# A change to a kernel

A Trainium2 kernel in raw Bass. Each change is traced through the code before it is run; then its result is given, and at the end why.

## The inputs

The reference program's inputs, by name, type and shape:

~~~text
x: float32 [128, 64, 128]
adj: float32 [128, 64, 64]
L0_gnn_W1: float32 [128, 64]
L0_gnn_b1: float32 [128]
L0_gnn_W2: float32 [128, 128]
L0_gnn_b2: float32 [128]
L0_gnn_Wa: float32 [128, 128]
L0_gnn_Wd1: float32 [128, 128]
L0_gnn_bd1: float32 [128]
L0_gnn_Wd2: float32 [128, 128]
L0_gnn_bd2: float32 [128]
L1_gnn_W: float32 [128, 128]
L1_gnn_b_lin: float32 [128]
L1_gnn_att_w1: float32 [128, 256]
L1_gnn_att_b1: float32 [128]
L1_gnn_att_w2: float32 [1, 128]
L1_gnn_att_b2: float32 [1]
L1_gnn_mlp_w1: float32 [128, 256]
L1_gnn_mlp_b1: float32 [128]
L1_gnn_mlp_w2: float32 [128, 128]
L1_gnn_mlp_b2: float32 [128]
L2_gnn_W: float32 [128, 128]
L2_gnn_b: float32 [128]
L3_gnn_W_msg: float32 [256, 128]
L3_gnn_W_upd: float32 [256, 128]
~~~

## The kernel

This version passes the check below. Parts that the changes do not touch are left out, as marked.

~~~python
from contextlib import ExitStack
import concourse.bass as bass
import numpy as np
from concourse import mybir
F32 = mybir.dt.float32
I32 = mybir.dt.int32
ALU = mybir.AluOpType
ACT = mybir.ActivationFunctionType
AX = mybir.AxisListType.X
P = 128
GRAPHS, NODES = 128, 64
NG = 64
CUTOFF = 5.0
TILES = GRAPHS // 2
PAIRS = NODES * NODES
BANK = 512
BLOCK = 16
BLOCKS = NODES // BLOCK
GT = 8
GROUPS = TILES // GT
GB = GT * P // BANK
CHAINS = 8 // (2 * GB)
# ... lines 23 to 29 stand in the diff
SMALL_SQ = 1.0 / 64
LN_EPS = 1e-5
class Chain:
    def __init__(self, nc, sem, name):
        self.nc, self.sem, self.done = nc, sem(name), 0
        self.signals = {kind: sem(name + "_" + kind) for kind in ("load", "late", "store", "side")}
# ... lines 36 to 38 left out
    def put(self, engine, emit, kind=None, at=0, first=None):
        at += self.done
        for s, count in [(self.sem, at)] * bool(at) + [(self.signals[k], n) for k, n in first]:
            engine.wait_ge(s, count)
        if kind is None:
            emit().then_inc(self.sem, 1)
        else:
            emit(self.signals[kind])
    def step(self, engine, emit):
        first, self.first = self.first, []
        if self.steps is None:
            self.put(engine, emit, first=first)
# ... lines 51 to 54 left out
    def beside(self, kind, engine, emit, signals):
        if self.steps is None:
            self.put(engine, emit, kind, first=self.first)
        else:
            self.steps.append((engine, emit, kind, self.count, self.first))
        self.signalled[kind] += signals
    def side(self, engine, emit, after=False):
        kept = self.first
        if after:
            self.through("side")
        self.beside("side", engine, lambda s: emit().then_inc(s, 1), 1)
        self.first = kept
    def transfer(self, kind, pairs):
        self.beside(kind, self.nc.sync, lambda s: [self.nc.sync.dma_start(dst, src).then_inc(s, 16)
                                                   for dst, src in pairs], 16 * len(pairs))
# ... lines 70 to 72 left out
        before = dict(self.signalled)
# ... lines 74 to 79 left out
def loop_together(turns, chains, body):
    for turn in range(turns):
        lists = [c.write(body, turn, n) for n, c in enumerate(chains)]
        for steps in zip(*lists):
            for c, (engine, emit, kind, at, first) in zip(chains, steps):
                c.put(engine, emit, kind, at, first)
# ... lines 86 to 89 left out
def build(nc, t, out):
    V, A, PE, GP, SP = nc.vector, nc.scalar, nc.tensor, nc.gpsimd, nc.sync
    ctx = ExitStack()
    with ctx:
        def sem(name):
            return ctx.enter_context(nc.semaphore(name))
        def sb(name, shape, dt=F32, where=ctx):
            return where.enter_context(nc.sbuf_tensor(name, shape, dt))
        def dram(name, shape):
            return nc.dram_tensor(name, shape, F32, kind="Internal").ap()
        PS = ctx.enter_context(nc.psum_tensor("PS", [P, 8, BANK], F32))
        def tiles(ap):
            return ap.rearrange("(t p) d -> p t d", p=P)
        x_in = tiles(t["x"].rearrange("b n d -> (b n) d"))
        x_out = tiles(out.rearrange("b n d -> (b n) d"))
        adj_pairs = t["adj"].rearrange("b i j -> b (i j)")
# ... lines 106 to 111 stand in the diff
        own_d = dram("own_d", [GRAPHS, BLOCKS, 2, BLOCK, P])
        att_d = dram("att_d", [GRAPHS * NODES, NODES])
        chains = [Chain(nc, sem, f"chain_{n}") for n in range(CHAINS)]
        cur = [chains[0], 0]
        def v(emit): cur[0].step(V, emit)
        def a(emit): cur[0].step(A, emit)
        def pe(emit): cur[0].step(PE, emit)
        def gp(emit): cur[0].step(GP, emit)
        def together(body):
            def one(turn, n):
                cur[0], cur[1] = chains[n], n
                body(turn * CHAINS + n, n)
            loop_together(GROUPS // CHAINS, chains, one)
            cur[0], cur[1] = chains[0], 0
            for c in chains:
                c.through("side")
                if c.signalled["store"]:
                    c.through("store")
                c.step(SP, lambda: SP.nop())
        def load(pairs):
            cur[0].transfer("load", pairs)
            cur[0].through("load")
        def store(pairs): cur[0].transfer("store", pairs)
        def stored(): cur[0].through("store")
        def beside(): cur[0].through("side")
        def const(name, shape):
            return sb(name, shape)
        W = {n: const("w_" + n, [P, P]) for n in
             ("WaT", "W2T", "Wd1T", "Wd2T", "WT", "Wm1LT", "Wm1RT", "Wm2T", "Wg", "Wmsg_s", "Wmsg_r", "Wub", "WsT", "WrT")}
        WrlT = const("WrlT", [P, 2 * P])
        W3 = const("W3", [P, 3 * P])
# ... lines 143 to 159 stand in the diff
                                    base=0, pattern=[[-1, P]], channel_multiplier=1))
        gp(lambda: GP.memset(ones[:], 1.0))
        gp(lambda: GP.memset(big[:, TILES * P:], 0.0))
        gp(lambda: GP.memset(w2sel[:], 0.0))
# ... lines 164 to 167 left out
        def across(ap):
            return ap.rearrange("(o n) -> o n", o=1).broadcast_to([P, ap.shape[0]])
        load([
            (W["WaT"][:], t["WaT"]), (W["W2T"][:], t["W2T"]), (W["Wd1T"][:], t["Wd1T"]),
            (W["Wd2T"][:], t["Wd2T"]), (W["WT"][:], t["WT"]), (W["Wm2T"][:], t["Wm2T"]),
            (W["Wm1LT"][:], t["Wm1T"][0:P, :]), (W["Wm1RT"][:], t["Wm1T"][P:2 * P, :]),
            (W["Wg"][:], t["L2_gnn_W"]),
            (W["Wmsg_s"][:], t["L3_gnn_W_msg"][0:P, :]), (W["Wmsg_r"][:], t["L3_gnn_W_msg"][P:2 * P, :]),
            (W["Wub"][:], t["L3_gnn_W_upd"][P:2 * P, :]), (W3[:, P:2 * P], t["L3_gnn_W_upd"][0:P, :]),
            (WrlT[:, 0:P], t["WattT"][P:2 * P, :]), (WrlT[:, P:2 * P], t["WattT"][0:P, :]),
            (W1two[0:NG, :], t["W1T"]), (W1two[NG:P, :], t["W1T"]),
            (cols["b1"][:], column(t["L0_gnn_b1"])), (cols["b2"][:], column(t["L0_gnn_b2"])),
            (cols["bd1"][:], column(t["L0_gnn_bd1"])), (cols["att_b1"][:], column(t["L1_gnn_att_b1"])),
            (cols["mlp_b1"][:], column(t["L1_gnn_mlp_b1"])),
            (cols["att_w2"][:], t["L1_gnn_att_w2"].rearrange("o p -> p o")),
            (cols["att_b2"][:], across(t["L1_gnn_att_b2"])),
            (rows["bd2"][:], across(t["L0_gnn_bd2"])), (rows["hb"][:], across(t["L1_gnn_b_lin"])),
            (rows["mlp_b2"][:], across(t["L1_gnn_mlp_b2"])), (rows["L2_b"][:], across(t["L2_gnn_b"])),
        ])
# ... lines 187 to 199 stand in the diff
        v(lambda: V.tensor_copy(W["WsT"][:], PS[:, 0, 0:P]))
        v(lambda: V.tensor_copy(W["WrT"][:], PS[:, 1, 0:P]))
        v(lambda: V.memset(tmpc[:], -LN2))
        pe(lambda: PE.matmul(PS[:, 2, 0:8], W["W2T"][:], tmpc[:], start=True, stop=True))
        v(lambda: V.tensor_tensor(cols["b2l"][:], cols["b2"][:], PS[:, 2, 0:1], ALU.add))
        pe(lambda: PE.matmul(PS[:, 0, 0:P], W["WsT"][:], W["Wub"][:], start=True, stop=True))
# ... lines 206 to 211 stand in the diff
            else:
                v(lambda: V.tensor_scalar(o, i, s1, s2, op0, op1))
        def tt(o, x, y, op):
            v(lambda: V.tensor_tensor(o, x, y, op))
        def stt(o, x, s, y, op0, op1):
            v(lambda: V.scalar_tensor_tensor(o, x, s, y, op0, op1))
        def recip(o, i):
            v(lambda: V.reciprocal(o, i))
        def act(o, i, f, scale=1.0, bias=0.0):
            a(lambda: A.activation(o, i, f, bias=bias, scale=scale))
        def rsum(o, i):
            v(lambda: V.tensor_reduce(o, i, AX, ALU.add))
        def series(o, q):
            ts(o, q, 1.0 / 11, ALU.mult)
            for d in (9, 7, 5, 3):
                stt(o, o, 1.0 / d, q, ALU.add, ALU.mult)
            ts(o, o, 1.0, ALU.add)
        def artanh_over(o, q, z, ratio, m, w):
            act(w, ratio, ACT.Ln)
            ts(m, z, 0.1, ALU.max)
            recip(m, m)
            stt(w, w, 0.5, m, ALU.mult, ALU.mult)
            series(o, q)
            tt(w, w, o, ALU.subtract)
            ts(m, q, SMALL_SQ, ALU.is_ge)
            tt(w, w, m, ALU.mult)
            tt(o, o, w, ALU.add)
        def artanh(o, z, q, ratio, m, w):
            ts(m, z, -1.0, ALU.mult, 1.0, ALU.add)
            recip(m, m)
            stt(ratio, z, 1.0, m, ALU.add, ALU.mult)
            tt(q, z, z, ALU.mult)
            artanh_over(o, q, z, ratio, m, w)
            tt(o, o, z, ALU.mult)
        with ExitStack() as c0:
            sq = sb("sq0", [P, P], where=c0)
            tt(sq[:], rows["hb"][:], rows["hb"][:], ALU.mult)
            rsum(tmpc[:, 0:1], sq[:])
            act(tmpc[:, 1:2], tmpc[:, 0:1], ACT.Sqrt)
            ts(tmpc[:, 1:2], tmpc[:, 1:2], MIN_NORM, ALU.max)
            recip(tmpc[:, 2:3], tmpc[:, 1:2])
            act(tmpc[:, 3:4], tmpc[:, 1:2], ACT.Tanh)
            ts(tmpc[:, 3:4], tmpc[:, 3:4], MAX_NORM, ALU.min)
            tt(tmpc[:, 3:4], tmpc[:, 3:4], tmpc[:, 2:3], ALU.mult)
# ... lines 256 to 261 stand in the diff
        def bc(col):
            return col.unsqueeze(2).broadcast_to([P, GT, P])
        def brow(row):
            return row[:].unsqueeze(1).broadcast_to([P, GT, P])
        def flat(buf):
            return buf[:].rearrange("p t d -> p (t d)")
        def S(n):
            return smalls[cur[1]][:, n, :]
        def place(n, width=P):
            first = (2 * cur[1] + n) * GB
# ... lines 272 to 291 stand in the diff
                    last = PE.transpose(to[:, k, :], SRC[:, k, :], ident[:])
                return last
# ... lines 294 to 303 stand in the diff
                for c in range(GB):
                    for n, (w, cols_of) in enumerate(parts):
                        last = PE.matmul(to[:, c * BANK:(c + 1) * BANK], w, cols_of(c),
                                         start=n == 0, stop=n == len(parts) - 1)
                return last
            if beside:
                cur[0].side(PE, go, after=True)
            else:
# ... lines 312 to 334 stand in the diff
            return [[sb(f"{n}{tag}{c}", [P, GT, width], where=where) for n in names] for c in range(CHAINS)]
        with ExitStack() as c1:
# ... lines 337 to 344 stand in the diff
                cur[0].side(A, lambda: A.activation(rf, sums, ACT.Copy), after=True)
            for c in chains:
                c.side(SP, lambda: SP.nop())
            for c in chains[1:]:
# ... lines 349 to 352 left out
        yT = sb("yT", [P, TILES * P])
        with ExitStack() as c2:
            filter_stage(nc, c2, PS, adj_pairs, adj_sq, rfT, yT, W1two, W["W2T"], cols)
        nc.all_engine_barrier()
        U = big[:, 0:TILES * NODES].rearrange("p (t j) -> p t j", j=NODES)
        VT = big[:, TILES * NODES:2 * TILES * NODES].rearrange("p (t j) -> p t j", j=NODES)
# ... lines 359 to 393 stand in the diff
                ts(S(6), S(6), MIN_NORM, ALU.max)
                ts(S(7), S(5), ONE_LESS, ALU.min)
                artanh(S(8), S(7), S(9), S(10), S(11), S(12))
                recip(S(13), S(5))
                recip(S(14), S(6))
                tt(S(8), S(8), S(13), ALU.mult)
                tt(S(8), S(8), S(6), ALU.mult)
                act(S(8), S(8), ACT.Tanh)
                ts(S(8), S(8), MAX_NORM, ALU.min)
# ... lines 403 to 410 stand in the diff
                ts(S(17), S(17), MIN_NORM, ALU.max)
# ... lines 412 to 432 stand in the diff
                tt(S(23), S(22), x2, ALU.add)
                tt(S(23), x2_1, S(23), ALU.subtract)
                tt(S(24), x2, x2, ALU.mult)
                tt(S(24), S(24), S(22), ALU.add)
                recip(S(24), S(24))
                tt(S(23), S(23), S(24), ALU.mult)
                tt(S(24), S(23), S(23), ALU.mult)
                tt(S(24), S(24), x2, ALU.mult)
                series(S(25), S(24))
                tt(S(25), S(25), S(23), ALU.mult)
                tt(S(25), S(25), x2_1, ALU.mult)
# ... lines 444 to 455 stand in the diff
                    for k in range(GT):
                        for b in range(2):
                            ri = slice(b * NODES, (b + 1) * NODES)
                            cj = slice(k * NODES, (k + 1) * NODES)
                            PE.matmul(PS[ri, first, cj], HT[:, k, ri], HT[:, k, ri], start=True, stop=True)
                            last = PE.matmul(PS[ri, first + 1, cj], ones[:], MX[:, k, ri], start=True, stop=True)
                    return last
                pe(dots)
                G = PS[:, first, 0:GT * NODES].rearrange("p (t j) -> p t j", j=NODES)
                Y2 = PS[:, first + 1, 0:GT * NODES].rearrange("p (t j) -> p t j", j=NODES)
                def of_i(col):
# ... lines 467 to 498 stand in the diff
        with ExitStack() as c4:
            attend_stage(nc, c4, PS, hw_d, own_d, att_d, U, VT, jmask, imask, w2sel, cols)
# ... lines 501 to 507 stand in the diff
            nc.all_engine_barrier()
            def two_blocks(buf):
# ... lines 510 to 535 stand in the diff
                act(ST[:], sup, ACT.Copy)
                side(UU[:], UU[:], brow(rows["mlp_b2"]), ALU.add)
                wide(1, [(W["Wm1LT"][:], half(SQ)), (W["Wm1RT"][:], half(ST))])
                act(flat(ST), columns(1), ACT.Silu, bias=cols["mlp_b1"][:])
# ... lines 540 to 550 stand in the diff
                recip(S(6), S(6))
                tt(S(6), S(6), S(5), ALU.mult)
                act(S(6), S(6), ACT.Tanh)
                recip(S(7), S(5))
# ... lines 555 to 577 stand in the diff
                ts(S(14), S(14), MAX_NORM, ALU.mult, 1.0, ALU.min)
                tt(S(15), S(13), S(14), ALU.mult)
                ts(S(15), S(15), MIN_NORM, ALU.max)
                ts(S(16), S(15), ONE_LESS, ALU.min)
                artanh(S(17), S(16), S(18), S(19), S(20), S(21))
# ... lines 583 to 629 stand in the diff
CHUNK = 1024
QUARTERS = PAIRS // CHUNK
N_CHUNKS = TILES * 2 * QUARTERS
HALF = PAIRS // 2
H_BUFS, GATE_BUFS, PR_BUFS = 6, 3, 2
# ... lines 635 to 638 left out
G_BUFS = 3
def filter_stage(nc, own, PS, adj_pairs, adj_sq, rfT, yT, W1two, W2T, cols):
    V, A, PE, GP, SP = nc.vector, nc.scalar, nc.tensor, nc.gpsimd, nc.sync
    def sem(name):
        return own.enter_context(nc.semaphore(name))
    def sb(name, shape):
        return own.enter_context(nc.sbuf_tensor(name, shape, F32))
    G = [sb(f"f_gauss{n}", [P, PAIRS]) for n in range(G_BUFS)]
    A2 = [[sb(f"f_sq{h}{b}", [P, HALF]) for b in range(2)] for h in range(2)]
    H = [sb(f"f_h{n}", [P, CHUNK]) for n in range(H_BUFS)]
# ... lines 649 to 660 left out
    def sp_program():
# ... lines 662 to 668 left out
        def load_squares(tile, h, b):
# ... lines 670 to 672 left out
            SP.dma_start(A2[h][b][:], row.broadcast_to([P, HALF])).then_inc(s_sq[h][b], 16)
# ... lines 674 to 681 left out
    def act_program():
        def half_of(tile, h):
            return G[tile % G_BUFS][:, h * HALF:(h + 1) * HALF]
        def squares(tile, h):
            if h == 0:
                A.wait_ge(s_adj[tile % G_BUFS], (tile // G_BUFS + 1) * 32)
            A.activation(half_of(tile, h), half_of(tile, h), ACT.Square, bias=cols["off"][:]).then_inc(s_diff, 1)
        def gauss(tile):
            for h in range(2):
                A.wait_ge(s_diff, 2 * tile + h + 1)
                A.activation(half_of(tile, h), half_of(tile, h), ACT.Exp, scale=COEFF).then_inc(s_gauss, 1)
# ... lines 693 to 695 left out
        for c in range(N_CHUNKS):
            tile, q, b = place(c)
            A.wait_ge(s_pre, c + 1)
            if c >= H_BUFS:
                A.wait_ge(s_post, c - H_BUFS + 1)
            A.activation(H[c % H_BUFS][:], pre(b), ACT.Softplus, bias=cols["b1"][:]).then_inc(s_ssp, 1)
# ... lines 702 to 706 left out
    def pe_program():
        def filters(tile, q):
            PE.wait_ge(s_gauss, 2 * tile + q // 2 + 1)
            if tile or q:
                PE.wait_ge(s_ssp, tile * 8 + 2 * q)
            for n in range(2):
                for b in range(2):
                    r = slice(b * NG, (b + 1) * NG)
                    last = PE.matmul(PS[:, 2 * b + n, :], W1two[r, :],
                                     G[tile % G_BUFS][r, q * CHUNK + n * BANK:q * CHUNK + (n + 1) * BANK],
                                     start=True, stop=True)
                    if n == 1:
                        last.then_inc(s_pre, 1)
        def messages(c):
            PE.wait_ge(s_ssp, c + 1)
            if c >= 2:
                PE.wait_ge(s_prod, c - 1)
            for n in range(2):
                last = PE.matmul(PS[:, 4 + 2 * (c % 2) + n, :], W2T[:], H[c % H_BUFS][:, n * BANK:(n + 1) * BANK],
                                 start=True, stop=True)
            last.then_inc(s_post, 1)
# ... lines 728 to 740 left out
    def gp_program():
        for c in range(N_CHUNKS):
# ... lines 743 to 749 left out
            squares = A2[h][b][:, (q % 2) * CHUNK:(q % 2 + 1) * CHUNK]
            GP.tensor_tensor(by_pair(GATE[c % GATE_BUFS][:]), rf, by_pair(squares), ALU.mult).then_inc(s_gate, 1)
    def dve_program():
        def total(c):
            tile, q, b = place(c)
            first = tile * P + b * NODES + q * (CHUNK // NODES)
            V.wait_ge(s_prod, c + 1)
            V.tensor_reduce(yT[:, first:first + CHUNK // NODES], by_pair(PR[c % PR_BUFS][:]), AX,
                            ALU.add).then_inc(s_sum, 1)
        for c in range(N_CHUNKS):
            V.wait_ge(s_post, c + 1)
            V.wait_ge(s_gate, c + 1)
            if c >= PR_BUFS:
                V.wait_ge(s_sum, c - PR_BUFS + 1)
            V.scalar_tensor_tensor(PR[c % PR_BUFS][:], post(c), cols["b2l"][:], GATE[c % GATE_BUFS][:],
                                   ALU.add, ALU.mult).then_inc(s_prod, 1)
# ... lines 766 to 773 left out
DT = 8
# ... lines 775 to 778 left out
def attend_stage(nc, own, PS, hw_d, own_d, att_d, U, VT, jmask, imask, w2sel, cols):
    V, A, PE, GP, SP = nc.vector, nc.scalar, nc.tensor, nc.gpsimd, nc.sync
    def sem(name):
        return own.enter_context(nc.semaphore(name))
    def sb(name, shape):
        return own.enter_context(nc.sbuf_tensor(name, shape, F32))
    HW = [sb(f"a_hw{n}", [P, P]) for n in range(2)]
    OWN = [sb(f"a_own{n}", [P, BLOCKS, P]) for n in range(2)]
    USRC = sb("a_u", [P, TILES, BLOCKS, NODES // 2])
    VD = [sb(f"a_vd{n}", [P, TILE_PAIRS]) for n in range(2)]
    UD = [sb(f"a_ud{n}", [P, TILE_PAIRS]) for n in range(2)]
    SI = [sb(f"a_silu{n}", [P, CHUNK]) for n in range(SI_BUFS)]
    ATT = [sb(f"a_att{n}", [P, BANK]) for n in range(2)]
    Z = 7
# ... lines 793 to 801 left out
    def sp_program():
# ... lines 803 to 810 left out
        def load_rows(tile):
            before(SP, s_pair, (tile - 1) * 8)
            n = tile % 2
            SP.dma_start(HW[n][:], hw_d[tile * P:(tile + 1) * P, :]).then_inc(s_rows[n], 16)
# ... lines 815 to 817 left out
        def store_att(g):
            SP.wait_ge(s_tanh, g + 1)
            for c in range(4):
                b, j = c // 2, c % 2
                for i in range(BLOCKS):
                    rows = 32 * c + DT * i
# ... lines 824 to 849 left out
    def dve_program():
        for tile in range(TILES):
# ... lines 852 to 854 left out
            V.tensor_tensor(VD[n][:].rearrange("p (i m) -> p i m", m=32),
                            VT[:, tile, :].unsqueeze(2).broadcast_to(shape),
                            jmask[:].unsqueeze(1).broadcast_to(shape), ALU.mult).then_inc(s_vd, 1)
    def pe_program():
        def bank(s, c):
            return PS[:, 2 * ((2 * s + c // 2) % SLOTS) + c % 2, :]
        def inputs(s):
            n = s // 4 % 2
            if s % 4 == 0:
                tile = s // 4
                PE.wait_ge(s_rows[n], (tile // 2 + 1) * 5 * 16)
                PE.wait_ge(s_vd, tile + 1)
                PE.wait_ge(s_ud, tile + 1)
# ... lines 868 to 873 left out
            for c in range(4):
                r = rows_of(c)
                last = PE.matmul(bank(s, c), OWN[n][r, s % BLOCKS, :], UD[n][r, part], start=False, stop=True)
                if c % 2:
                    last.then_inc(s_pair, 1)
        def dots(s):
# ... lines 880 to 883 left out
            PE.wait_ge(s_silu, 2 * s + 2)
            for c in range(4):
                last = PE.matmul(PS[32 * c:32 * c + 32, Z, :], w2sel[:, 32 - lane:64 - lane],
                                 SI[(2 * s + c // 2) % SI_BUFS][:, c % 2 * BANK:(c % 2 + 1) * BANK],
                                 start=head, stop=True, skip_group_check=True)
            last.then_inc(s_dot, 1)
# ... lines 890 to 894 left out
    def act_program():
        def attention(g):
            A.wait_ge(s_dot, (g + 1) * 4 * DT)
            before(A, s_out[g % 2], g // 2 * 16 * 16)
            A.activation(ATT[g % 2][:], PS[:, Z, :], ACT.Tanh, scale=0.5, bias=cols["att_b2"][:]).then_inc(s_tanh, 1)
        for p in range(2 * SETS):
            slot = 2 * (p % SLOTS)
            A.wait_ge(s_pair, p + 1)
            before(A, s_dot, (p - SI_BUFS) // 2 + 1)
            A.activation(SI[p % SI_BUFS][:], PS[:, slot:slot + 2, :].rearrange("p b n -> p (b n)"), ACT.Silu,
                         bias=cols["att_b1"][:]).then_inc(s_silu, 1)
# ... lines 906 to 936 left out
~~~

## The check

Each version is built for the chip and then run in the instruction-level simulator with its race detector on. The run must end, and the outputs must be finite and agree with the reference within bounds. A version can fail by a data race, a semaphore race, a deadlock, NaN or inf, wrong values, a read of memory that it has not written, or a refusal by the build. The simulator fills memory that was never written with NaN and refuses most reads of bytes that still belong to an earlier tile.

## Change 1, to the kernel above

~~~diff
--- before.py
+++ after.py
@@ -23,7 +23,6 @@
 LN2 = float(np.log(2.0))
 OFFSETS = np.linspace(0.0, CUTOFF, NG, dtype=np.float32)
 COEFF = float(np.float32(-0.5) / ((OFFSETS[1] - OFFSETS[0]) * (OFFSETS[1] - OFFSETS[0])))
-EXP_CAP = 2.0 ** 60
 MIN_NORM = 1e-15
 MAX_NORM = 1.0 - 0.004
 ONE_LESS = 1.0 - 1e-7
@@ -106,6 +105,7 @@
         adj_rows = tiles(t["adj"].rearrange("b i j -> (b i) j"))
         adjT_rows = tiles(t["adjT"].rearrange("b j i -> (b j) i"))
         adj_sq = dram("adj_sq", [GRAPHS, PAIRS])
+        xc_d = dram("xc_d", [GRAPHS * NODES, P])
         x1_d = dram("x1_d", [GRAPHS * NODES, P])
         h_d = dram("h_d", [GRAPHS * NODES, P])
         hw_d = dram("hw_d", [GRAPHS * NODES, P])
@@ -143,17 +143,18 @@
         W1two = const("W1two", [P, P])
         w2sel = const("w2sel", [P, 64])
         cols = {n: const("c_" + n, [P, 1]) for n in
-                ("b1", "b2", "b2l", "bd1", "bd1l", "att_b1", "mlp_b1", "att_w2", "att_b2", "off", "hb2")}
+                ("b1", "b2", "b2l", "bd1", "att_b1", "mlp_b1", "att_w2", "att_b2", "off", "hb2", "wd2m", "bd2m", "wh")}
         rows = {n: const("r_" + n, [P, P]) for n in ("bd2", "hb", "mlp_b2", "L2_b")}
         ident = const("ident", [P, P])
+        same = const("same", [P, NODES])
         ones = const("ones", [P, NODES])
         big = sb("big", [P, TILES * P + NODES])
         rfT = big
         x2_all = const("x2_all", [P, TILES])
+        mean_all = const("mean_all", [P, TILES])
         cs_all = const("cs_all", [P, TILES])
         smalls = [const(f"small{n}", [P, 30, GT]) for n in range(CHAINS)]
         tmpc = const("tmpc", [P, 8])
-        half_col = const("half_col", [P, 1])
         off_i = sb("off_i", [P, 1], I32)
         gp(lambda: GP.memset(ident[:], 0.0))
         gp(lambda: GP.affine_select(out=ident[:], in_=ident[:], compare_op=ALU.not_equal, fill=1.0,
@@ -187,13 +188,13 @@
         jmask, imask = const("jmask", [P, P // 4]), const("imask", [P, BLOCK])
         v(lambda: V.tensor_reduce(jmask[:], ident[:].rearrange("p (b j) -> p j b", b=4), AX, ALU.add))
         v(lambda: V.tensor_reduce(imask[:], ident[:].rearrange("p (b i) -> p i b", i=BLOCK), AX, ALU.add))
+        v(lambda: V.tensor_tensor(same[:], ident[:, 0:NODES], ident[:, NODES:P], ALU.add))
         early = ExitStack()
         ad = sb("ad", [P, PAIRS], where=early)
         chains[0].transfer("late", [(ad[:], adj_pairs)])
         v(lambda: V.tensor_copy(w2sel[:, 32:33], cols["att_w2"][:]))
         v(lambda: V.tensor_copy(cols["off"][:], off_i[:]))
         v(lambda: V.tensor_scalar(cols["off"][:], cols["off"][:], -CUTOFF, 1.0 / (NG - 1), ALU.mult, ALU.mult))
-        v(lambda: V.tensor_scalar(cols["bd1l"][:], cols["bd1"][:], -LN2, None, ALU.add))
         v(lambda: V.tensor_scalar(cols["att_b2"][:], cols["att_b2"][:], 0.5, None, ALU.mult))
         pe(lambda: PE.transpose(PS[:, 0, 0:P], W["Wmsg_s"][:], ident[:]))
         pe(lambda: PE.transpose(PS[:, 1, 0:P], W["Wmsg_r"][:], ident[:]))
@@ -206,6 +207,9 @@
         pe(lambda: PE.matmul(PS[:, 1, 0:P], W["WrT"][:], W["Wub"][:], start=True, stop=True))
         v(lambda: V.tensor_copy(W3[:, 0:P], PS[:, 0, 0:P]))
         v(lambda: V.tensor_copy(W3[:, 2 * P:3 * P], PS[:, 1, 0:P]))
+        v(lambda: V.memset(W["WsT"][:], -LN2))
+        pe(lambda: PE.matmul(PS[:, 3, 0:P], W["WsT"][:], W["Wd2T"][:], start=True, stop=True))
+        v(lambda: V.tensor_tensor(rows["bd2"][:], rows["bd2"][:], PS[:, 3, 0:P], ALU.add))
         def ts(o, i, s1, op0, s2=None, op1=None):
             if op1 is None:
                 v(lambda: V.tensor_scalar(o, i, s1, None, op0))
@@ -256,6 +260,12 @@
             ts(rows["hb"][:], rows["hb"][:], tmpc[:, 3:4], ALU.mult)
             tt(sq[:], rows["hb"][:], rows["hb"][:], ALU.mult)
             rsum(cols["hb2"][:], sq[:])
+            tt(sq[:], W["WT"][:], rows["hb"][:], ALU.mult)
+            rsum(cols["wh"][:], sq[:])
+            for mean, full in ((cols["wd2m"], W["Wd2T"]), (cols["bd2m"], rows["bd2"])):
+                rsum(mean[:], full[:])
+                ts(mean[:], mean[:], 1.0 / P, ALU.mult)
+                ts(full[:], full[:], mean[:], ALU.subtract)
             chains[0].through("late")
             tt(ad[:], ad[:], ad[:], ALU.mult)
             store([(adj_sq, ad[:])])
@@ -272,20 +282,29 @@
             return PS[:, first:first + GB * width // P, :].rearrange("p b (t d) -> p (b t) d", d=width)
         def columns(n):
             return place(n).rearrange("p t d -> p (t d)")
-        def norm_relu(X, XC, SQ, H, extra=None, read_beside=False):
+        def centred(X, XC):
             rsum(S(0), X[:])
             ts(S(0), S(0), 1.0 / P, ALU.mult)
             tt(XC[:], X[:], bc(S(0)), ALU.subtract)
-            squares(S(1), XC, SQ)
-            ts(S(1), S(1), 1.0 / P, ALU.mult, LN_EPS, ALU.add)
-            act(S(1), S(1), ACT.Sqrt)
-            recip(S(1), S(1))
-            if extra is not None:
-                tt(S(1), S(1), extra, ALU.mult)
-            if read_beside:
-                beside()
-            stt(H[:], XC[:], 0.0, bc(S(1)), ALU.max, ALU.mult)
-        def turn_tiles(SRC, n, DST, beside=False):
+        def over_deviation(o, sums):
+            ts(o, sums, 1.0 / P, ALU.mult, LN_EPS, ALU.add)
+            act(o, o, ACT.Sqrt)
+            recip(o, o)
+        def each_tile(emit):
+            v(lambda: [emit(k) for k in range(GT)][-1])
+        def dot_rows(o, x, y, out, least=None):
+            s, op = (1.0, ALU.mult) if least is None else (least, ALU.max)
+            each_tile(lambda k: V.scalar_tensor_tensor(out[:, k, :], x[:, k, :], s, y[:, k, :], op, ALU.mult,
+                                                       accum_out=o[:, k:k + 1]))
+        def scaled_sum(out, x, scale, y, sums=None):
+            each_tile(lambda k: V.scalar_tensor_tensor(out[:, k, :], x[:, k, :], scale[:, k:k + 1], y[:, k, :],
+                                                       ALU.mult, ALU.add,
+                                                       accum_out=None if sums is None else sums[:, k:k + 1]))
+        def spread(o, X, SQ, mean):
+            minus = mean
+            a(lambda: [A.activation(SQ[:, k, :], X[:, k, :], ACT.Square, bias=minus[:, k:k + 1],
+                                    accum_out=o[:, k:k + 1]) for k in range(GT)][-1])
+        def turn_tiles(SRC, n, DST, beside=False, f=ACT.Copy):
             to = place(n)
             def go():
                 for k in range(GT):
@@ -294,10 +313,10 @@
             if beside:
                 copy, sums = flat(DST), columns(n)
                 cur[0].side(PE, go, after=True)
-                cur[0].side(A, lambda: A.activation(copy, sums, ACT.Copy), after=True)
+                cur[0].side(A, lambda: A.activation(copy, sums, f), after=True)
                 return
             pe(go)
-            act(flat(DST), columns(n), ACT.Copy)
+            act(flat(DST), columns(n), f)
         def wide(at, parts, beside=False):
             to = columns(at)
             def go():
@@ -312,23 +331,16 @@
                 pe(go)
         def half(buf):
             return lambda c: flat(buf)[:, c * BANK:(c + 1) * BANK]
-        def per_tile(n, lhs, rhs, width=P):
+        def per_tile(n, lhs, rhs, width=P, more=None):
             region = place(n, width)
             def go():
                 for k in range(GT):
                     last = PE.matmul(region[:, k, :], lhs(k), rhs(k), start=True, stop=True)
+                    if more is not None:
+                        last = PE.matmul(more[0][:, k:k + 1], lhs(k), more[1], start=True, stop=True)
                 return last
             pe(go)
             return region
-        def ssp(o, i, bias, bias_l):
-            act(o, i, ACT.Exp, bias=bias)
-            ts(o, o, EXP_CAP, ALU.min)
-            act(o, o, ACT.Ln, scale=0.5, bias=half_col[:])
-            stt(o, i, bias_l, o, ALU.add, ALU.max)
-        v(lambda: V.memset(half_col[:], 0.5))
-        def squares(o, X, SQ):
-            act(SQ[:], X[:], ACT.Square)
-            rsum(o, SQ[:])
         def side(o, x, y, op):
             cur[0].side(GP, lambda: GP.tensor_tensor(o, x, y, op))
         def buffers(names, tag, where, width=P):
@@ -337,8 +349,16 @@
             bufs = buffers(("X", "XC", "SQ", "H", "HT"), "1", c1)
             def prepare(g, n):
                 X, XC, SQ, H, HT = bufs[n]
-                load([(X[:], x_in[:, bass.ds(g * GT, GT), :])])
-                norm_relu(X, XC, SQ, H, read_beside=True)
+                nodes = bass.ds(g * GT, GT)
+                stored()
+                load([(X[:], x_in[:, nodes, :])])
+                centred(X, XC)
+                v(lambda: V.tensor_copy(mean_all[:, nodes], smalls[n][:, 0, :]))
+                store([(tiles(xc_d)[:, nodes, :], XC[:])])
+                dot_rows(S(1), XC, XC, SQ)
+                over_deviation(S(1), S(1))
+                beside()
+                stt(H[:], XC[:], 0.0, bc(S(1)), ALU.max, ALU.mult)
                 turn_tiles(H, 0, HT, beside=True)
                 wide(1, [(W["WaT"][:], half(HT))], beside=True)
                 rf, sums = rfT[:, bass.ds(g * (GT * P), GT * P)], columns(1)
@@ -359,35 +379,40 @@
         VP = sb("VP", [P, TILES, NODES])
         with ExitStack() as c3:
             bufs = buffers(("X", "XC", "SQ", "H", "HT", "MX"), "3", c3)
-            pair_bufs = buffers(("y2", "a1", "den", "n1", "q", "z", "m", "w", "T", "oy"), "q", c3, NODES)
+            pair_bufs = buffers(("y2", "a1", "den", "n1", "q", "z", "m", "w", "T", "oy", "oy2", "om"), "q", c3, NODES)
             def own_rows(u, b, i):
                 return own_d.rearrange("(t b) i u n d -> b i u n t d", b=2)[b, i, u]
             def between(g, n):
                 X, XC, SQ, H, HT, MX = bufs[n]
-                y2, a1, den, n1, q, z, m, w, T, oy = (x[:] for x in pair_bufs[n])
+                y2, a1, den, n1, q, z, m, w, T, oy, oy2, om = (x[:] for x in pair_bufs[n])
                 nodes = bass.ds(g * GT, GT)
+                spare = PS[:, 2 * GB * cur[1], 0:GT]
                 stored()
-                cur[0].transfer("late", [(X[:], x_in[:, nodes, :])])
+                cur[0].transfer("late", [(X[:], tiles(xc_d)[:, nodes, :])])
                 to = columns(0)
                 pe(lambda: [PE.matmul(to[:, c * BANK:(c + 1) * BANK], W["Wd1T"][:],
                                       yT[:, bass.ds(g * (GT * P) + c * BANK, BANK)],
                                       start=True, stop=True) for c in range(GB)][-1])
-                ssp(flat(HT), columns(0), cols["bd1"][:], cols["bd1l"][:])
+                act(flat(HT), columns(0), ACT.Softplus, bias=cols["bd1"][:])
                 cur[0].through("late")
                 side(X[:], X[:], brow(rows["bd2"]), ALU.add)
-                y3 = per_tile(1, lambda k: HT[:, k, :], lambda k: W["Wd2T"][:])
-                beside()
-                tt(X[:], y3, X[:], ALU.add)
-                store([(tiles(x1_d)[:, nodes, :], X[:])])
-                norm_relu(X, XC, SQ, H)
-                side(SQ[:], H[:], H[:], ALU.mult)
-                turn_tiles(H, 0, HT)
-                mx = per_tile(1, lambda k: HT[:, k, :], lambda k: W["WT"][:])
+                y3 = per_tile(1, lambda k: HT[:, k, :], lambda k: W["Wd2T"][:], more=(spare, cols["wd2m"][:]))
+                beside()
+                tt(XC[:], y3, X[:], ALU.add)
+                v(lambda: V.scalar_tensor_tensor(mean_all[:, nodes], spare, cols["bd2m"][:], mean_all[:, nodes],
+                                                 ALU.add, ALU.add))
+                store([(tiles(x1_d)[:, nodes, :], XC[:])])
+                turn_tiles(XC, 0, HT, f=ACT.Relu)
+                mx = per_tile(1, lambda k: HT[:, k, :], lambda k: W["WT"][:], more=(spare, cols["wh"][:]))
                 act(MX[:], mx, ACT.Copy)
-                beside()
-                rsum(S(2), SQ[:])
-                side(XC[:], MX[:], brow(rows["hb"]), ALU.mult)
-                squares(S(3), MX, SQ)
+                dot_rows(S(1), XC, XC, SQ)
+                over_deviation(S(1), S(1))
+                dot_rows(S(2), XC, XC, SQ, least=0.0)
+                dot_rows(S(3), MX, MX, SQ)
+                tt(S(4), spare, S(1), ALU.mult)
+                tt(S(0), S(1), S(1), ALU.mult)
+                tt(S(2), S(2), S(0), ALU.mult)
+                tt(S(3), S(3), S(0), ALU.mult)
                 act(S(5), S(2), ACT.Sqrt)
                 act(S(6), S(3), ACT.Sqrt)
                 ts(S(5), S(5), MIN_NORM, ALU.max)
@@ -403,8 +428,6 @@
                 tt(S(8), S(8), S(14), ALU.mult)
                 tt(S(15), S(8), S(8), ALU.mult)
                 tt(S(15), S(15), S(3), ALU.mult)
-                beside()
-                rsum(S(4), XC[:])
                 tt(S(16), S(8), S(4), ALU.mult)
                 ts(S(16), S(16), 2.0, ALU.mult, 1.0, ALU.add)
                 stt(S(17), S(15), cols["hb2"][:], S(16), ALU.mult, ALU.add)
@@ -412,21 +435,29 @@
                 recip(S(17), S(17))
                 ts(S(15), S(15), -1.0, ALU.mult, 1.0, ALU.add)
                 tt(S(15), S(15), S(17), ALU.mult)
-                side(SQ[:], brow(rows["hb"]), bc(S(15)), ALU.mult)
                 stt(S(16), S(16), cols["hb2"][:], S(8), ALU.add, ALU.mult)
                 tt(S(16), S(16), S(17), ALU.mult)
-                tt(H[:], MX[:], bc(S(16)), ALU.mult)
-                beside()
-                tt(H[:], H[:], SQ[:], ALU.add)
-                squares(S(18), H, SQ)
+                tt(S(18), S(16), S(3), ALU.mult)
+                tt(S(22), S(15), S(4), ALU.mult)
+                stt(S(18), S(22), 2.0, S(18), ALU.mult, ALU.add)
+                tt(S(18), S(18), S(16), ALU.mult)
+                tt(S(22), S(15), S(15), ALU.mult)
+                stt(S(18), S(22), cols["hb2"][:], S(18), ALU.mult, ALU.add)
+                ts(S(18), S(18), 0.0, ALU.max)
                 act(S(19), S(18), ACT.Sqrt)
                 ts(S(19), S(19), MIN_NORM, ALU.max)
                 recip(S(19), S(19))
                 ts(S(19), S(19), MAX_NORM, ALU.mult, 1.0, ALU.min)
-                tt(H[:], H[:], bc(S(19)), ALU.mult)
+                tt(S(15), S(15), S(19), ALU.mult)
+                side(SQ[:], brow(rows["hb"]), bc(S(15)), ALU.mult)
+                tt(S(16), S(16), S(19), ALU.mult)
+                tt(S(16), S(16), S(1), ALU.mult)
+                x2, x2_1 = S(20), S(21)
+                tt(S(19), S(19), S(19), ALU.mult)
+                tt(x2, S(18), S(19), ALU.mult)
+                beside()
+                scaled_sum(H, MX, S(16), SQ)
                 turn_tiles(H, 0, HT, beside=True)
-                squares(S(20), H, SQ)
-                x2, x2_1 = S(20), S(21)
                 v(lambda: V.tensor_copy(x2_all[:, nodes], x2))
                 ts(x2_1, x2, -1.0, ALU.mult, 1.0, ALU.add)
                 ts(S(22), x2, -2.0, ALU.mult, 1.0, ALU.add)
@@ -444,12 +475,6 @@
                 cs = S(25)
                 v(lambda: V.tensor_copy(cs_all[:, nodes], cs))
                 beside()
-                r = per_tile(0, lambda k: HT[:, k, :], lambda k: WrlT[:], 2 * P)
-                act(XC[:], r[:, :, 0:P], ACT.Copy)
-                tt(SQ[:], r[:, :, P:2 * P], bc(cs), ALU.mult)
-                store([(tiles(h_d)[:, nodes, :], H[:]), (tiles(hw_d)[:, nodes, :], XC[:])]
-                      + [(own_rows(u, b, i)[:, nodes, :], buf[b * NODES + i * BLOCK:b * NODES + (i + 1) * BLOCK])
-                         for u, buf in enumerate((XC, SQ)) for b in range(2) for i in range(BLOCKS)])
                 act(MX[:], HT[:], ACT.Square)
                 first = 2 * GB * cur[1]
                 def dots():
@@ -467,32 +492,42 @@
                     return col.unsqueeze(2).broadcast_to([P, GT, NODES])
                 act(y2, Y2, ACT.Copy)
                 side(den, y2, of_i(x2), ALU.mult)
-                ts(oy, y2, -1.0, ALU.mult, 1.0, ALU.add)
+                act(a1, G, ACT.Copy, scale=-2.0, bias=1.0)
+                side(n1, a1, y2, ALU.add)
+                act(oy, Y2, ACT.Copy, scale=-1.0, bias=1.0)
                 side(m, oy, of_i(x2_1), ALU.mult)
-                ts(a1, G, -2.0, ALU.mult, 1.0, ALU.add)
-                stt(q, G, -2.0, y2, ALU.mult, ALU.add)
-                tt(q, q, of_i(x2), ALU.add)
+                r = per_tile(0, lambda k: HT[:, k, :], lambda k: WrlT[:], 2 * P)
+                stored()
+                act(XC[:], r[:, :, 0:P], ACT.Copy)
+                tt(SQ[:], r[:, :, P:2 * P], bc(cs), ALU.mult)
+                store([(tiles(h_d)[:, nodes, :], H[:]), (tiles(hw_d)[:, nodes, :], XC[:])]
+                      + [(own_rows(u, b, i)[:, nodes, :], buf[b * NODES + i * BLOCK:b * NODES + (i + 1) * BLOCK])
+                         for u, buf in enumerate((XC, SQ)) for b in range(2) for i in range(BLOCKS)])
                 beside()
                 tt(den, den, a1, ALU.add)
-                side(n1, a1, y2, ALU.add)
                 ts(den, den, MIN_NORM, ALU.max)
-                tt(T, den, m, ALU.mult)
-                recip(T, T)
-                beside()
-                tt(a1, T, m, ALU.mult)
-                stt(q, q, 0.0, a1, ALU.max, ALU.mult)
-                side(oy, oy, oy, ALU.mult)
+                side(oy2, oy, oy, ALU.mult)
+                recip(den, den)
+                tt(q, n1, of_i(x2_1), ALU.subtract)
+                side(om, m, den, ALU.mult)
+                stt(q, q, 0.0, den, ALU.max, ALU.mult)
                 act(z, q, ACT.Sqrt)
-                tt(m, T, den, ALU.mult)
-                tt(m, m, den, ALU.mult)
-                stt(w, z, 1.0, m, ALU.add, ALU.mult)
-                stt(w, z, 1.0, w, ALU.add, ALU.mult)
-                artanh_over(T, q, z, w, m, w)
-                tt(T, T, a1, ALU.mult)
-                beside()
-                tt(VT[:, nodes, :], oy, T, ALU.mult)
+                act(w, z, ACT.Ln, bias=1.0)
+                beside()
+                act(om, om, ACT.Ln)
+                ts(z, z, 0.1, ALU.max)
+                recip(z, z)
+                stt(w, om, -0.5, w, ALU.mult, ALU.add)
+                tt(w, w, z, ALU.mult)
+                series(T, q)
+                tt(w, w, T, ALU.subtract)
+                ts(m, q, SMALL_SQ, ALU.is_ge)
+                tt(w, w, m, ALU.mult)
+                tt(T, T, w, ALU.add)
+                tt(T, T, den, ALU.mult)
+                side(VT[:, nodes, :], oy2, T, ALU.mult)
                 tt(m, T, of_i(x2_1), ALU.mult)
-                tt(VP[:, nodes, :], m, of_i(x2_1), ALU.mult)
+                side(VP[:, nodes, :], m, of_i(x2_1), ALU.mult)
                 stt(U[:, nodes, :], m, -1.0, n1, ALU.mult, ALU.mult)
             together(between)
         nc.all_engine_barrier()
@@ -501,7 +536,7 @@
         nc.all_engine_barrier()
         with ExitStack() as c5:
             bufs = buffers(("X", "XC", "SQ", "H", "ST", "UU", "AV", "AB", "ABT"), "5", c5)
-            pair_bufs = buffers(("at", "am"), "p", c5, NODES)
+            pair_bufs = buffers(("at", "am", "tm", "dg"), "p", c5, NODES)
             for c in range(CHAINS):
                 for buf in bufs[c][-3:]:
                     v(lambda buf=buf: V.memset(buf[:], 0.0))
@@ -510,26 +545,28 @@
                 return [(slice(0, NODES), buf[0:NODES, :, 0:NODES]), (slice(NODES, P), buf[NODES:P, :, NODES:P])]
             def finish(g, n):
                 X, XC, SQ, H, ST, UU, AV, AB, ABT = bufs[n]
-                at, am = pair_bufs[n]
+                at, am, tm, dg = pair_bufs[n]
                 nodes = bass.ds(g * GT, GT)
                 cur[0].transfer("load", [(at[:], tiles(att_d)[:, nodes, :]), (am[:], adj_rows[:, nodes, :]),
-                                         (H[:], tiles(h_d)[:, nodes, :])])
+                                         (tm[:], adjT_rows[:, nodes, :]), (H[:], tiles(h_d)[:, nodes, :])])
                 stored()
                 cur[0].transfer("late", [(X[:], tiles(x1_d)[:, nodes, :])]
                                 + [(blk, adj_rows[r, nodes, :]) for r, blk in two_blocks(AB)]
                                 + [(blk, adjT_rows[r, nodes, :]) for r, blk in two_blocks(ABT)])
                 cur[0].through("load")
-                ts(at[:], at[:], 0.5, ALU.mult, 0.5, ALU.add)
                 side(UU[:], H[:], bc(cs_all[:, nodes]), ALU.mult)
                 turn_tiles(UU, 1, SQ, beside=True)
+                ts(at[:], at[:], 0.5, ALU.mult, 0.5, ALU.add)
+                rsum(S(25), am[:])
                 tt(am[:], am[:], at[:], ALU.mult)
                 tt(at[:], am[:], U[:, nodes, :], ALU.mult)
                 rsum(S(0), at[:])
+                side(dg[:], same[:].unsqueeze(1).broadcast_to([P, GT, NODES]),
+                     S(0).unsqueeze(2).broadcast_to([P, GT, NODES]), ALU.mult)
+                tt(am[:], am[:], VP[:, nodes, :], ALU.mult)
+                beside()
                 for r, blk in two_blocks(AV):
-                    tt(blk, am[r, :, :], VP[r, nodes, :], ALU.mult)
-                small = smalls[cur[1]]
-                v(lambda: [V.scalar_tensor_tensor(AV[:, k, :], ident[:], small[:, 0, k:k + 1], AV[:, k, :],
-                                                  ALU.mult, ALU.add) for k in range(GT)][-1])
+                    tt(blk, am[r, :, :], dg[r, :, :], ALU.add)
                 turn_tiles(AV, 0, XC)
                 beside()
                 sup = per_tile(1, lambda k: H[:, k, :], lambda k: XC[:, k, :])
@@ -540,11 +577,10 @@
                 z2 = per_tile(0, lambda k: ST[:, k, :], lambda k: W["Wm2T"][:])
                 beside()
                 tt(UU[:], z2, UU[:], ALU.add)
-                side(XC[:], H[:], UU[:], ALU.mult)
-                squares(S(1), UU, SQ)
-                x2 = S(3)
-                v(lambda: V.tensor_copy(x2, x2_all[:, nodes]))
-                ts(S(4), S(3), -1.0, ALU.mult, 1.0, ALU.add)
+                dot_rows(S(1), UU, UU, SQ)
+                dot_rows(S(2), H, UU, SQ)
+                x2 = x2_all[:, nodes]
+                ts(S(4), x2, -1.0, ALU.mult, 1.0, ALU.add)
                 act(S(5), S(1), ACT.Sqrt)
                 ts(S(5), S(5), MIN_NORM, ALU.max)
                 ts(S(6), S(4), MIN_NORM, ALU.max)
@@ -555,23 +591,24 @@
                 tt(S(6), S(6), S(7), ALU.mult)
                 tt(S(8), S(6), S(6), ALU.mult)
                 tt(S(8), S(8), S(1), ALU.mult)
-                beside()
-                rsum(S(2), XC[:])
                 tt(S(9), S(6), S(2), ALU.mult)
                 ts(S(9), S(9), 2.0, ALU.mult, 1.0, ALU.add)
-                tt(S(10), S(8), S(3), ALU.mult)
+                tt(S(10), S(8), x2, ALU.mult)
                 tt(S(10), S(10), S(9), ALU.add)
                 ts(S(10), S(10), MIN_NORM, ALU.max)
                 recip(S(10), S(10))
                 tt(S(4), S(4), S(6), ALU.mult)
                 tt(S(4), S(4), S(10), ALU.mult)
-                side(UU[:], UU[:], bc(S(4)), ALU.mult)
                 tt(S(9), S(9), S(8), ALU.add)
                 tt(S(9), S(9), S(10), ALU.mult)
-                tt(H[:], H[:], bc(S(9)), ALU.mult)
-                beside()
-                tt(H[:], H[:], UU[:], ALU.add)
-                squares(S(11), H, SQ)
+                tt(S(11), S(9), x2, ALU.mult)
+                tt(S(12), S(4), S(2), ALU.mult)
+                stt(S(11), S(12), 2.0, S(11), ALU.mult, ALU.add)
+                tt(S(11), S(11), S(9), ALU.mult)
+                tt(S(12), S(4), S(4), ALU.mult)
+                tt(S(12), S(12), S(1), ALU.mult)
+                tt(S(11), S(11), S(12), ALU.add)
+                ts(S(11), S(11), 0.0, ALU.max)
                 act(S(12), S(11), ACT.Sqrt)
                 ts(S(13), S(12), MIN_NORM, ALU.max)
                 recip(S(14), S(13))
@@ -583,47 +620,59 @@
                 recip(S(15), S(15))
                 tt(S(17), S(17), S(15), ALU.mult)
                 tt(S(17), S(17), S(14), ALU.mult)
-                tt(H[:], H[:], bc(S(17)), ALU.mult)
+                tt(S(4), S(4), S(17), ALU.mult)
+                side(UU[:], UU[:], bc(S(4)), ALU.mult)
+                tt(S(9), S(9), S(17), ALU.mult)
+                beside()
+                scaled_sum(H, H, S(9), UU)
                 act(H[:], H[:], ACT.Silu)
-                squares(S(22), H, SQ)
+                dot_rows(S(22), H, H, SQ)
                 act(S(23), S(22), ACT.Sqrt)
                 ts(S(23), S(23), MIN_NORM, ALU.max)
                 recip(S(24), S(23))
                 act(S(23), S(23), ACT.Tanh)
                 ts(S(23), S(23), MAX_NORM, ALU.min)
                 tt(S(23), S(23), S(24), ALU.mult)
-                tt(H[:], H[:], bc(S(23)), ALU.mult)
                 cur[0].through("late")
-                tt(X[:], X[:], H[:], ALU.add)
-                rsum(S(25), AB[:])
+                scaled_sum(X, H, S(23), X, sums=S(0))
+                ts(S(0), S(0), -1.0 / P, ALU.mult)
+                spread(S(1), X, SQ, S(0))
+                over_deviation(S(1), S(1))
                 ts(S(25), S(25), 1e-8, ALU.add)
                 act(S(25), S(25), ACT.Sqrt)
                 recip(S(25), S(25))
-                norm_relu(X, XC, SQ, H, extra=S(25))
+                tt(S(1), S(1), S(25), ALU.mult)
+                tt(S(0), S(0), S(1), ALU.mult)
+                small = smalls[cur[1]]
+                a(lambda: [A.activation(H[:, k, :], X[:, k, :], ACT.Relu, scale=small[:, 1, k:k + 1],
+                                        bias=small[:, 0, k:k + 1]) for k in range(GT)][-1])
                 side(X[:], X[:], brow(rows["L2_b"]), ALU.add)
                 sup = per_tile(0, lambda k: H[:, k, :], lambda k: ABT[:, k, :])
                 act(ST[:], sup, ACT.Copy)
                 y = per_tile(1, lambda k: ST[:, k, :], lambda k: W["Wg"][:])
-                tt(SQ[:], y, bc(S(25)), ALU.mult)
-                beside()
-                tt(X[:], X[:], SQ[:], ALU.add)
-                norm_relu(X, XC, SQ, H)
+                beside()
+                scaled_sum(X, y, S(25), X, sums=S(0))
+                ts(S(0), S(0), -1.0 / P, ALU.mult)
+                spread(S(1), X, SQ, S(0))
+                over_deviation(S(1), S(1))
+                tt(S(0), S(0), S(1), ALU.mult)
+                a(lambda: [A.activation(H[:, k, :], X[:, k, :], ACT.Relu, scale=small[:, 1, k:k + 1],
+                                        bias=small[:, 0, k:k + 1]) for k in range(GT)][-1])
+                side(X[:], X[:], bc(mean_all[:, nodes]), ALU.add)
                 turn_tiles(H, 0, UU)
-                rsum(S(26), ABT[:])
+                rsum(S(26), tm[:])
                 ts(S(27), S(26), 0.0, ALU.is_gt)
                 ts(S(26), S(26), 1.0, ALU.max)
                 recip(S(26), S(26))
                 tt(S(26), S(26), S(27), ALU.mult)
                 y = per_tile(0, lambda k: UU[:, k, :], lambda k: W3[:, 0:2 * P], 2 * P)
                 act(XC[:], y[:, :, 0:P], ACT.Copy)
+                beside()
                 tt(X[:], y[:, :, P:2 * P], X[:], ALU.add)
                 y = per_tile(0, lambda k: UU[:, k, :], lambda k: W3[:, 2 * P:3 * P])
-                tt(SQ[:], y, bc(S(27)), ALU.mult)
-                side(X[:], X[:], SQ[:], ALU.add)
+                scaled_sum(X, y, S(27), X)
                 y = per_tile(1, lambda k: AB[:, k, :], lambda k: XC[:, k, :])
-                tt(H[:], y, bc(S(26)), ALU.mult)
-                beside()
-                tt(X[:], X[:], H[:], ALU.add)
+                scaled_sum(X, y, S(26), X)
                 store([(x_out[:, nodes, :], X[:])])
             together(finish)
         nc.all_engine_barrier()
~~~

### Trace

1. Hunks in order.
- EXP_CAP, `bd1l` and `half_col` go. `xc_d`, `same`, `mean_all`, `wd2m`, `bd2m` and `wh` come.
- Constants: -LN2 is folded into `rows["bd2"]` through PSUM bank 3. `Wd2T` and `bd2` are centred, and `wh` is formed.
- Helpers: `centred`, `over_deviation`, `dot_rows`, `scaled_sum`, `spread`, `f=` in `turn_tiles`, `more=` in `per_tile`.
- `prepare`: `stored()`, a store of XC to `xc_d`, the mean saved.
- `between`: centred data, `spare` in PSUM, norms by algebra, the `r` block moved below `dots`, a new pair block.
- `finish`: `tm` and `dg`, norms by algebra, fused sums, relu with scale and bias.

2. PSUM numbers. GB = 8*128/512 = 2 and CHAINS = 2. Chain 0 has `place(0)` = banks 0,1 and `place(1)` = banks 2,3. Chain 1 has 4,5 and 6,7. `spare` is bank 0 or 4, columns 0:8. Can the extra matmul destroy live data? At y3, `act(flat(HT), columns(0), ACT.Softplus, ...)` has already read banks 0,1 as an earlier step. Each matmul is a single one with start and stop, so clearing bits loses no partial sum. The V read of `spare` is a step before `turn_tiles(XC, 0, HT, f=ACT.Relu)` rewrites bank 0. The second `spare` follows the copy of `columns(0)`, and `tt(S(4), spare, S(1))` reads it before the next transpose. These accesses are ordered.

3. Constants. The matmul of WsT (all -LN2) with Wd2T gives -LN2 times the column sums in every row, which is what softplus minus ln 2 needs. WsT had its last read in the bank 0 product one chain step before. `rsum(mean[:], full[:])` then runs on the folded bd2 and the uncentred Wd2T, after the fold. `wh` uses `rows["hb"]` after its scaling. The loop passes `mean[:]` by value, so there is no late binding.

4. Deferred emits run after both bodies are written, so `cur[1]` inside a lambda would name the wrong chain. `prepare` uses `smalls[n]`, with n a parameter. `S(..)` is evaluated at the call in `dot_rows`, `scaled_sum` and `spread`. `finish` binds `small` before its lambdas, and `spare` is bound at the top. No new lambda reads `cur`.

5. `prepare`, trip 0: `stored()` comes before this stage's first store. Chain 0 already owes 16 from `adj_sq`; chain 1 may have 0. How `through` treats zero is left out. A wait for 0 would be harmless in `wait_ge`. Middle trip: XC is rewritten by `centred` after `stored()`, so the previous DMA has read it. H is rewritten after `beside()`, so the PE side transpose has read it. Last trip: `if c.signalled["store"]: c.through("store")` completes `xc_d` before `between` loads it.

6. `between`, first half. X takes `xc_d`; GP adds bd2 after `through("late")`; `beside()` precedes `tt(XC[:], y3, X[:], ...)`. XC is stored while only read, until `stored()` just before `act(XC[:], r[...])`. H and SQ, stored in the previous trip, are protected by the opening `stored()`. HT is relu(XC) transposed and unscaled, so S(2), S(3) and S(4) are corrected by S1 squared, S1 squared and S1. That matches.

7. Norm algebra: S18 = S16(S16*S3 + 2*S15*S4) + S15^2*hb2, clamped at 0. S19 then scales S15 and S16, and x2 = S18*S19^2. The GP side reads S15 and writes SQ; meanwhile V writes only S16, S19 and S20. `beside()` stands before `scaled_sum(H, MX, S(16), SQ)`. S(1) survives, because artanh takes S(8) to S(12).

8. Pair block. Does moving `r` overwrite G and Y2? `r` spans banks 0-3, and the last PSUM reads, `act(a1, G, ...)` and `act(oy, Y2, ...)`, are earlier main steps. HT is not changed in between, since the square goes to MX. GP's den, n1 and m are mutually independent, and all end at `beside()` before `tt(den, den, a1, ...)`. `om` reads m and den while V only reads den. The next write of m, `ts(m, q, SMALL_SQ, ...)`, is after the second `beside()`. The final sides read oy2, T, m and S(21); the next trip meets `beside()` after y3 before rewriting any of them.

9. Values: n1 - (1-x2) = y2 - 2G + x2. den - q = (1-x2)(1-y2) = m, so 1-z^2 = m/den = om, and artanh z = ln(1+z) - 0.5 ln(om), as `stt(w, om, -0.5, w, ...)` forms. x2 and y2 are bounded by MAX_NORM^2, which keeps m positive. The log stays finite.

10. Legality. `act(w, z, ACT.Ln, bias=1.0)` uses an immediate, while the removed code used a column for 0.5. The ScalarE page of the Trainium skill allows immediate or per-partition scale and bias; whether the builder holds a constant for 1.0 is not printed. `scaled_sum(X, y, ...)` has one PSUM tensor and one SBUF tensor, within the PSUM page's limit of one PSUM input for VectorE. GP's new operands are all SBUF. The one-column matmuls write fp32 words.

11. `finish`. `rsum(S(25), am[:])` precedes the masking of am, so it equals the row sum of AB. `same` is 1 where p%64 == j, so `dg` supplies the old diagonal; GP reads S(0) and V leaves it until `beside()`. SQ, the transposed UU, survives to `wide`, and `dot_rows` overwrites it only after z2. S11 = S9(S9*x2 + 2*S4*S2) + S4^2*S1, which matches. S25 is untouched by S(17)-S(24).

12. The tail. X lacks only its mean, to which layer norm is indifferent. `spread` squares X + (-mean), and the relu uses scale S1 and bias -mean*S1, positive factors only. The side adding L2_b ends at `beside()` before `scaled_sum(..., sums=S(0))`. The side adding `mean_all` ends before `tt(X[:], y[:, :, P:2 * P], ...)`. `tm` is loaded before use and gives the ABT sums. `store` ends the trip, and `stored()` precedes the next X load.

13. Multi-instruction steps signal on the last one. Each k writes its own columns, none reads another's result, and the VectorE and ScalarE queues are strict FIFO.

14. Space, filter stage, taking 32 B for each small column: weights 9728, W1two 512, w2sel 256, cols 416, rows 2048, ident 512, same 256, ones 256, big 33024, three `_all` 768, smalls 1920, tmpc and off_i 64, masks 192. That is 49952. yT brings 82720; G, A2, H, three gates and two products add 126976, giving 209696 against about 212,800. About 3,100 B remain, if left-out lines add little. `between`: 82720 + 16384 + 49152 + 49152 = 197408. It fits.

15. Weighing: no ordering or value fault was found. The riskiest new access is the moved `r` product over banks 0-3 holding G and Y2; it is closed by `act(oy, Y2, ACT.Copy, scale=-1.0, bias=1.0)` being an earlier main step. The remaining doubts are the bias constant, the tight filter space and the zero store wait. The forecast is a pass.

Verdict before the run: it passes the check (chance of passing: 82 in 100).

### Result

The version failed with a semaphore race.

~~~text
SemaphoreRace: Pool (I-21596) increments semaphore 104:chain_0_side from 64 to 65 and is not ordered after Activation (I-21565)'s wait for it >= 63, which can be met by PE (I-21548) (incremented it to 63) and also by this update: on hardware the wait may pass after either.
~~~

## Trying a fix

The message says that Pool's increment 64 to 65 of `chain_0_side` may satisfy Activation's wait for 63 in place of PE's increment. Recounted: `prepare` gives 16 sides, the SP `nop` likely 17, and four trips of eleven in `between` 61. In the first `finish` trip UU makes 62, the transpose on PE 63, its copy on Activation 64, and `dg` 65. The change's `side(dg[:], ...)` follows `turn_tiles(UU, 1, SQ, beside=True)` and waits only for the main chain, which has joined neither PE nor Activation. If Pool finishes `dg` first, 62 becomes 63 and Activation copies PSUM too early. A repair can order `dg` after that wait: `after=True` on this one side does it, holding back no Vector step. The other printed sides follow a main join or wait themselves.

~~~diff
--- before.py
+++ after.py
@@ -342,6 +342,6 @@
             pe(go)
             return region
-        def side(o, x, y, op):
-            cur[0].side(GP, lambda: GP.tensor_tensor(o, x, y, op))
+        def side(o, x, y, op, after=False):
+            cur[0].side(GP, lambda: GP.tensor_tensor(o, x, y, op), after=after)
         def buffers(names, tag, where, width=P):
             return [[sb(f"{n}{tag}{c}", [P, GT, width], where=where) for n in names] for c in range(CHAINS)]
@@ -563,5 +563,5 @@
                 rsum(S(0), at[:])
                 side(dg[:], same[:].unsqueeze(1).broadcast_to([P, GT, NODES]),
-                     S(0).unsqueeze(2).broadcast_to([P, GT, NODES]), ALU.mult)
+                     S(0).unsqueeze(2).broadcast_to([P, GT, NODES]), ALU.mult, after=True)
                 tt(am[:], am[:], VP[:, nodes, :], ALU.mult)
                 beside()
~~~

Pool now waits for 64 before `dg`, and Activation raises 64 only after its own wait for 63. The increment to 65 is therefore ordered after that wait. No count changes, and every awaited increment is issued earlier, so no deadlock arises. Operands stay bound as arguments of `side`. The remaining risk is a fault later in `finish`, or values out of bounds, that the race hid. Chance of passing: 85 in 100.

The patched version passed the check.

The run confirms that the wait on `dg` removes the reported race, and that no later fault or wrong value appears in the simulator; the patched version was not run on a chip. The patch cures the fault and keeps the change whole. It gives up the overlap of `dg` with the transposes and copy of UU. The try's "holding back no Vector step" is true only of new waits: the Vector steps after the next `beside()` wait for `dg`, which now starts only after that copy. The signal from the SP `nop`, which with the 16 of `prepare` makes 17, rests partly on left-out lines, though 61 agrees with the message. That `after=True` makes Pool wait for 64 rests on `through`, whose body is left out too.

## Why change 1 failed

The message reports a breach of this rule: a wait must not be meetable by an increment that it did not count, unless that increment is ordered after the wait or after the increments counted. Before the change VectorE built the diagonal with `ident` and `small`, so no side signal was issued between the copy of UU and the `beside()` after `turn_tiles(AV, 0, XC)`.

A chip could be harmed too: a semaphore counts increments from any engine, so the copy could take stale sums, or collide with PE in one bank, which the PSUM page of the Trainium skill calls an error (not run).

The trace in hindsight. Step 11 stopped short. It tested `dg` only for its data, "GP reads S(0) and V leaves it until `beside()`", and not for its increment. It assumed that a side operation with ordered operands also has an ordered signal. The printed code showed otherwise: `beside("side", ...)` puts every engine on one count per chain, and `self.first = kept` keeps the waits that `after=True` adds out of the following main steps. Replaying the counts there would have shown the early 63.

Step 3 also misstates a distance: the WrT product and two copies stand between the last read of `WsT` and its memset. The order still holds. Step 15 carried the gap of step 11 into its forecast of a pass, and named the `r` product as the riskiest access where the fault lay in the signal of `dg`. Its doubts about the bias, the space and the zero wait did not stop the patched version.

To carry over. When a change adds an operation that signals a semaphore shared by several engines, replay its count against every wait still pending there, and check that the new increment is ordered after each such wait, or after the increments it counts, even if its data operands are safe.
